# A change to a kernel

A Trainium2 kernel in raw Bass for eight cores. Each change is traced through the code before it is run; then its result is given, and at the end why.

## The inputs

From the reference program:

~~~python
kernel_name = 'mk_adaln_ffn_d4_seqx_r8_904e47'
~~~

The reference program's inputs, by name, type and shape, before any split over the cores:

~~~text
x: float32 [128, 32, 512]
cond_128: float32 [128, 128]
fside_S_0: float32 [32]
L0_cond_W0: float32 [128, 128]
L0_cond_b0: float32 [128]
L0_cond_W1: float32 [128, 128]
L0_cond_b1: float32 [128]
L0_cond_W2: float32 [128, 8]
L0_cond_b2: float32 [8]
L0_cond_weight: float32 [8, 32, 32, 1]
L0_cond_bias_k: float32 [8, 32]
L0_ffn_W: float32 [512, 512]
L0_ffn_bias: float32 [512]
L0_ffn_A: float32 [16, 16, 512]
L0_ffn_Bf: float32 [16, 512, 16]
L0_ffn_coeffs: float32 [16]
L0_ffn_scales: float32 [16]
L1_cond_weight: float32 [32, 8, 9]
L1_cond_c_weight: float32 [32, 128]
L1_ffn_router_w: float32 [4, 512]
L1_ffn_A: float32 [4, 16, 512]
L1_ffn_B: float32 [4, 512, 16]
L2_cond_W0: float32 [128, 128]
L2_cond_b0: float32 [128]
L2_cond_W1: float32 [128, 128]
L2_cond_b1: float32 [128]
L2_cond_W2: float32 [128, 8]
L2_cond_b2: float32 [8]
L2_cond_weight: float32 [8, 32, 32, 1]
L2_cond_bias_k: float32 [8, 32]
L2_ffn_weight: float32 [512, 512]
L2_ffn_bias: float32 [512]
L2_ffn_lora_A: float32 [3, 16, 512]
L2_ffn_lora_B: float32 [3, 512, 16]
L2_ffn_lora_start_indices: int32 [4]
L3_cond_weight: float32 [32, 8, 9]
L3_cond_c_weight: float32 [32, 128]
L3_ffn_inter_w: float32 [512, 2048]
L3_ffn_inter_b: float32 [2048]
L3_ffn_output_w: float32 [2048, 512]
L3_ffn_output_b: float32 [512]
~~~

## The kernel

This version passes the check below. Parts that the changes do not touch are left out, as marked.

~~~python
from contextlib import ExitStack
import numpy as np
import concourse.bass as bass
from concourse import mybir
F32 = mybir.dt.float32
F32R = mybir.dt.float32r
I32 = mybir.dt.int32
ALU = mybir.AluOpType
ACT = mybir.ActivationFunctionType
AXX = mybir.AxisListType.X
CORES = 8
P = 128
B_ALL, C, D = 128, 32, 512
B = B_ALL // CORES
ROWS = B * C
NB = P // C
T = B // NB
S = D // P
HALVES = 2
HR = ROWS // HALVES
HT = T // HALVES
HB = B // HALVES
G = 4
CG = C // G
GR = P // G
GP = G // 2
BP = HB // G
KW = 9
PAD = KW // 2
SHIFTS = 3
# ... lines 31 to 44 left out
W0, W2 = 0, 1
PIECES = 2 + 2 * GROUPS
RAW_SLOTS, SPLIT_SLOTS, HID_SLOTS = 2, 4, 3
def up_piece(g):
    return 2 + 2 * g
def down_piece(g):
    return 3 + 2 * g
# ... lines 52 to 57 left out
FIRST, FIRST_W = columns(
    ("condT", B), ("W0_0", P), ("W0_2", P), ("b0_0", 1), ("b0_2", 1), ("coef", ER), ("scal", ER), ("W1_0", P),
    ("W1_2", P), ("b1_0", 1), ("b1_2", 1), ("W2_0", MK), ("W2_2", MK), ("b2", 2 * MK), ("in_tile", T), ("place", P),
    ("cw1", P), ("cw3", P), ("fside", G))
FIRST_PARTS = {"first": slice(0, FIRST["W2_0"].start), "second": slice(FIRST["W2_0"].start, FIRST["cw1"].start),
               "third": slice(FIRST["cw1"].start, FIRST_W)}
MIXP, MIXP_W = columns(("mask", NB), ("bk0", MK), ("bk2", MK), ("wk0", C * MK), ("ident", P), ("adapter", 1), ("of_tile", T),
# ... lines 65 to 70 left out
BANDS_W = 2 * SHIFTS * GR
# ... lines 72 to 82 left out
def program(nc, a, out):
    with ExitStack() as ctx:
        def sb(name, shape, dt=F32):
            return ctx.enter_context(nc.sbuf_tensor(name, shape, dt))
        def sem(name):
            return ctx.enter_context(nc.semaphore(name))
        def hi_lo(name, shape):
            return {part: sb(f"{name}_{part}", shape, F32R) for part in ("hi", "lo")}
        psum = ctx.enter_context(nc.psum_tensor("psum", [P, 8, 512], F32))
        hid = {part: sb(f"hidden_{part}", [P, HID_SLOTS, ROWS], F32R) for part in ("hi", "lo")}
        act2 = hi_lo("turned", [P, S * ROWS])
        win = sb("windows", [P, B, P + 2])
# ... lines 95 to 98 left out
        raw = sb("piece_raw", [P, RAW_SLOTS, S, D])
        piece_all = {part: [sb(f"piece_{part}{n}", [P, S * (WIDE2 if n == W2 else D)], F32R)
                            for n in range(SPLIT_SLOTS)] for part in ("hi", "lo")}
        res = sb("residual", [P, B * G, S, CG])
        rows_all = sb("rows", [P, T * WIDE2])
        conv_pre = sb("conv_with_context", [P, 2, NB, P])
# ... lines 105 to 109 left out
        bands = sb("bands", [P, 2, SHIFTS, GR])
        ids = sb("ids", [R2, IDS_W], I32)
        conv_all = merge[:, 0:S * ROWS]
        conv = conv_all.rearrange("p (j r) -> p j r", j=S)
# ... lines 114 to 130 left out
        ctxb = sb("context_bias", [P, 2, HALVES, G * BP])
# ... lines 132 to 136 left out
        w2 = {part: tiles[W2][:].rearrange("p (s f) -> p s f", s=S) for part, tiles in piece_all.items()}
# ... lines 138 to 144 left out
        w_sum, a2_sum = sb("chunks_summed", [P, D]), sb("a2_summed", [P, R2])
# ... lines 146 to 151 left out
        bias_rows = hid["hi"][:, 0]
# ... lines 153 to 158 left out
        att_placed, conv_turned = sem("att_placed"), sem("conv_turned")
        spread_done, z0_done, mixed0 = sem("spread_done"), sem("z0_done"), sem("mixed0")
        turned, convolved = sem("turned"), sem("convolved")
# ... lines 162 to 166 left out
        w2_summed, a2_summed = sem("w2_summed"), sem("a2_summed")
        w0_hi, x_hi, win_kept = sem("w0_hi"), sem("x_hi"), sem("win_kept")
        gate_exp, gatedT_hi, sums_kept = sem("gate_exp"), sem("gatedT_hi"), sem("sums_kept")
        x2_hi, z_kept, midT_hi = sem("x2_hi"), sem("z_kept"), sem("midT_hi")
        conv_kept, feat_kept, conv3_hi = sem("conv_kept"), sem("feat_kept"), sem("conv3_hi")
# ... lines 172 to 178 left out
        w0_added, x1_done = sem("w0_added"), sem("x1_done")
        conv_based, gate_shifted, gated_done = sem("conv_based"), sem("gate_shifted"), sem("gated_done")
        att_ready, bias_split, bias_copied = sem("att_ready"), sem("bias_split"), sem("bias_copied")
        gatedT_lo, x2_done, x2_lo = sem("gatedT_lo"), sem("x2_done"), sem("x2_lo")
        midT_masked, midT_lo, x3_done = sem("midT_masked"), sem("midT_lo"), sem("x3_done")
        conv3_lo, hid_lo, out_done, chain = sem("conv3_lo"), sem("hid_lo"), sem("out_done"), sem("vector_chain")
        filled, w0_lo = sem("filled"), sem("w0_lo")
        small_split, pool_chain = sem("small_split"), sem("gpsimd_chain")
        piece_split = sem("piece_split")
        ident = mixp[:, MIXP["ident"]]
        rank_in = [merge[:, MERGE[f"A{e}"]] for e in range(ER)]
        rank_out = [merge[:, MERGE[f"Bf{e}"]] for e in range(ER)]
        scale = first[:, FIRST["coef"]]
        condT = first[:, FIRST["condT"]]
        small_b1 = lora[:, 0:D], {k: v[:, 0:D] for k, v in low2.items()}
        small_b2 = lora[:, D:LORA_W], {k: v[:, D:LORA_W] for k, v in low2.items()}
        small_a2 = (later[:, LATER["A2"]].rearrange("p (s f) -> p s f", s=S), {k: v[:, :, D:] for k, v in w2.items()})
# ... lines 196 to 216 stand in the diff
        turned_bias = psum[:, 3, P:2 * P]
        def sums_ps(s):
            return psum[:, 5, s * SUM_W:(s + 1) * SUM_W]
        def gatedT_ps(h):
            return psum[0:E1 * R, (3, 6)[h], 0:HR]
        def up_ps(f):
            return psum[:, (f + 2) % 4, :]
        def z_ps(t):
            return psum[:, 2 * (t % 2):2 * (t % 2) + 2, 0:WIDE2 // 2]
        def midT_ps(h):
            return psum[0:R2, (7, 0)[h], 0:HR]
        def res_half(h):
            return res[:, h * HB * G:(h + 1) * HB * G].rearrange("p b s c -> p s b c")
        def input_part(v, k, h):
            return v[:].rearrange("p (s b c) -> p s b c", s=S, c=CG)[:, 2 * k:2 * k + 2, h * HB * G:(h + 1) * HB * G]
        def by_group(v):
            return v.rearrange("p (b c) -> p b c", c=CG)
        def piece_part(part, n, q):
            return w2[part][:, q, 0:D] if n == W2 else piece[part][n % SPLIT_SLOTS][:, q]
# ... lines 236 to 239 left out
        def quad(q):
            return slice(q * NB, (q + 1) * NB)
        def bias_diagonal(eng, part):
            return eng.tensor_tensor(
                diag[part].rearrange("p (t f) -> p t f", t=T), ident.unsqueeze(1).to_broadcast([P, T, P]),
                aggb_split[:, 1, ("hi", "lo").index(part)].bitcast(F32).unsqueeze(2).to_broadcast([P, T, P]), ALU.mult)
        def mixing_products(eng, s, layer, ts=slice(0, T)):
            n = ts.stop - ts.start
            return eng.tensor_tensor(
                prod[:, ts], mixp[:, MIXP[f"wk{layer}"]].rearrange("p (o k) -> p o k", o=C).unsqueeze(1)
                .to_broadcast([P, n, C, MK]), att[:, ts, s, :].unsqueeze(2).to_broadcast([P, n, C, MK]), ALU.mult)
        def mixing_matrix(eng, layer, ts=slice(0, T)):
            n = ts.stop - ts.start
            eng.tensor_tensor(
                mix[layer][:, ts].rearrange("p t (r o) -> p t r o", o=C),
                agg[:, ts].unsqueeze(2).to_broadcast([P, n, NB, C]),
                mixp[:, MIXP["mask"]].unsqueeze(1).unsqueeze(3).to_broadcast([P, n, NB, C]), ALU.mult)\
# ... lines 257 to 259 left out
        def _(sp):
            def load(name, dst):
                sp.dma_start(dst, a[name]).then_inc(loaded[name], 16)
            def load_piece(n):
                sp.dma_start(raw[:, n % RAW_SLOTS].rearrange("p s f -> p (s f)"), a["pieces"][n - 1])\
# ... lines 265 to 271 left out
            def load_x(h):
                sp.dma_start(res[:, h * HB * G:(h + 1) * HB * G].rearrange("p b s c -> p (b s c)"), a[f"x{h}"])\
# ... lines 274 to 277 left out
            def load_w0(n):
                sp.dma_start(raw[:, W0, 2 * n:2 * n + 2].rearrange("p s f -> p (s f)"),
# ... lines 280 to 288 left out
            for h in range(HALVES):
# ... lines 290 to 294 left out
            load_piece(W2)
            load("lora", lora[:])
            sp.wait_ge(w0_lo, S)
            load_piece(up_piece(0))
            sp.wait_ge(piece_split, W2)
            sp.wait_ge(w2_summed, 1)
            load_piece(down_piece(0))
# ... lines 302 to 311 left out
        def _(pool):
            link = Links(pool, pool_chain)
            nc.gpsimd.memset(ones, 1.0).then_inc(filled, 1)
            for end in (0, P + 1):
                nc.gpsimd.memset(win[:, :, end:end + 1], 0.0).then_inc(filled, 1)
            nc.gpsimd.memset(midS[:].bitcast(F32), 0.0).then_inc(filled, 1)
            nc.gpsimd.memset(aggb_four[:], 0.0).then_inc(filled, 1)
            nc_sum = nc.gpsimd.tensor_tensor
            def small_low(n, src, parts):
                pool.wait_ge(small_hi, n)
                nc.gpsimd.tensor_tensor(parts["lo"], src, parts["hi"].bitcast(F32), ALU.subtract)\
                    .then_inc(small_split, 1)
            def piece_low(n, chunks=range(S)):
                for q in chunks:
                    pool.wait_ge(piece_hi, S * (n - 1) + q + 1)
                    part = {k: piece_part(k, n, q) for k in piece}
                    last = nc.gpsimd.tensor_tensor(part["lo"], raw[:, n % RAW_SLOTS, q], part["hi"].bitcast(F32),
# ... lines 329 to 333 left out
            nc.gpsimd.tensor_tensor(low_rank["lo"]["A"], rank_in[1], low_rank["hi"]["A"].bitcast(F32),
                                    ALU.subtract).then_inc(a_lo, 1)
            for q in range(S):
                pool.wait_ge(w0_hi, q + 1)
                nc.gpsimd.tensor_tensor(piece["lo"][W0][:, q], raw[:, W0, q], piece["hi"][W0][:, q].bitcast(F32),
                                        ALU.subtract).then_inc(w0_lo, 1)
            pool.wait_ge(mix_ready, HALVES)
            pool.wait_ge(loaded["mix_b"], 16)
            mixing_products(nc.gpsimd, 1, 2).then_inc(prod2_ready, 1)
            pool.wait_ge(bias_split, 1)
            pool.wait_ge(bias_used, 1)
            bias_diagonal(nc.gpsimd, "hi").then_inc(diag_hi, 1)
            bias_diagonal(nc.gpsimd, "lo").then_inc(diag_lo, 1)
            small_low(A2S, *small_a2)
            piece_low(W2)
            a2 = later[:, LATER["A2"]].rearrange("p (s f) -> p s f", s=S)
            link(nc_sum(a2_sum[:], a2[:, 0], a2[:, 1], ALU.add))
# ... lines 351 to 363 stand in the diff
        def _(pe):
            def product(dst, lhsT, rhs, start=True, stop=True):
                return nc.tensor.matmul(dst, lhsT, rhs, start=start, stop=stop)
            TERMS = (("hi", "hi"), ("lo", "hi"), ("hi", "lo"))
            def turned_in(v, h):
                return {k: x[:].rearrange("p (s r) -> p s r", s=S)[:, :, half(h)] for k, x in v.items()}
            def hidden_layer(n, src):
                for s, layer in enumerate((0, 2)):
                    last = product(psum[:, n, s * B:(s + 1) * B], first[:, FIRST[f"W{n}_{layer}"]], src(s))
                last.then_inc(h_done, 1)
            def do_attention():
                pe.wait_ge(loaded["second"], 16)
                pe.wait_ge(h_gelu, 2)
                for s, layer in enumerate((0, 2)):
                    last = product(psum[0:B, 2, s * MK:(s + 1) * MK], h1[:, s, :], first[:, FIRST[f"W2_{layer}"]])
                last.then_inc(att_done, 1)
            def keep_warm(n):
                for _ in range(n):
                    product(psum[:, 7, 0:P], ones, ones)
            def merge_whole(chunks):
                pe.wait_ge(bf_scaled, 1)
                for q in chunks:
                    product(psum[:, 4 + q, :], rank_in[0][:, tile(q)], rank_out[0], True, False)
            def merge_term(n):
                u, v = TERMS[n]
                pe.wait_ge(a_lo if u == "lo" else a_hi, 1)
                pe.wait_ge(bf_lo if v == "lo" else bf_hi, 1)
                for q in range(S):
                    last = product(psum[:, 4 + q, :], low_rank[u]["A"][:, tile(q)], low_rank[v]["Bf"], False, n == 2)
                    if n == 2:
                        last.then_inc(merged, 1)
            def spread_bias2(bank):
                pe.wait_ge(diag_hi, 1)
                product(psum[:, bank, :], ones_r[:], diag["hi"], True, False)
                pe.wait_ge(diag_lo, 1)
                product(psum[:, bank, :], ones_r[:], diag["lo"], False, True).then_inc(spread_done, 1)
            def turn_bias0():
                pe.wait_ge(bias_copied, 1)
                nc.tensor.transpose(turned_bias, aggb_four[:].rearrange("p i f -> p (i f)"), ident)\
                    .then_inc(bias_turned, 1)
            def do_sums(chunks):
                for s in chunks:
                    w = w_sum[:, s * P:(s + 1) * P] if s < S else a2_sum[:]
                    last = product(sums_ps(s)[0:w.shape[1]], w, ones[:, 0:SUM_W])
                if S in chunks:
                    last.then_inc(sums_done, 1)
# ... lines 410 to 422 left out
            product(psum[:, 3, 0:T * 2 * MK], first[0:B, FIRST["place"]],
# ... lines 424 to 430 left out
            def do_mix0(s, h):
                for t in range(HT * h, HT * (h + 1)):
                    last = product(psum[:, s, tile(t)], rows[:, t, tile(s)], mix[0][:, t, :], False, t == T - 1)
                if h == HALVES - 1:
                    last.then_inc(mixed0, 1)
            def do_z0(h, k, n, chunks=range(S)):
                i, j = TERMS[n]
                pe.wait_ge(w0_lo if i == "lo" else w0_hi, k + 1)
                pe.wait_ge(x_lo if j == "lo" else x_hi, k + 1)
                for s in chunks:
                    if k == 0 and n == 0 and s % 2 == 0:
                        pe.wait_ge(w0_added, 2 * h + s // 2 + 1)
                    last = product(bank_pair(h)[:, s, :], piece[i][W0][:, k, tile(s)],
                                   act2[j][:, k * ROWS + h * HR:k * ROWS + (h + 1) * HR],
# ... lines 445 to 476 stand in the diff
                    cw = first[:, FIRST[("cw1", "cw3")[layer]]].rearrange("p (g f) -> p g f", g=G)
                    for g in range(G):
                        for pair in range(G):
                            last = product(psum[GR * pair:GR * (pair + 1), 0, 0:2 * HALVES * G * BP]
                                           .rearrange("p (n h g b) -> p n h g b", n=2, h=HALVES, g=G)[:, layer, :, g, :],
                                           cw[:, g, :],
                                           condT.rearrange("p (h q b) -> p h q b", h=HALVES, q=G)[:, :, pair, :])
                last.then_inc(ctx_done, 1)
            pe.wait_ge(bias_kept, 1)
            for s in range(S):
                rows8 = slice(s * P // S, s * P // S + 2 * T)
                last = product(psum[:, s, :], ones_r[rows8], bias_rows[rows8], True, False)
            last.then_inc(bias_used, 1)
            pe.wait_ge(loaded["xr"], 16)
            for h in range(HALVES):
                pe.wait_ge(mix_ready, h + 1)
                for s in range(S):
                    do_mix0(s, h)
            for k in range(S):
                for n in range(3):
                    do_z0(0, k, n)
            pe.wait_ge(x_lo, S)
            pe.wait_ge(loaded["third"], 16)
# ... lines 500 to 506 stand in the diff
                for n in range(3):
                    do_z0(1, k, n, range(2, S))
                if k == 0:
                    pe.wait_ge(ctx_kept, 1)
                    do_conv(0, 0)
                elif k == 2:
                    do_back(0, 0)
                    do_back(0, 1)
            def do_feat(t):
                pe.wait_ge(conv_kept, GP * (t // HT + 1))
                for j in range(S):
                    for part in range(G):
                        last = product(feat_ps(t // HT)[GR * part:GR * (part + 1), t % HT, :],
                                       conv[:, j, t * P + GR * part:t * P + GR * (part + 1)],
# ... lines 521 to 524 left out
            def do_gated_turn(h):
                pe.wait_ge(gated_done, h + 1)
                for t in range(HT * h, HT * (h + 1)):
                    last = nc.tensor.transpose(gatedT_ps(h)[:, t % HT * P:(t % HT + 1) * P],
                                               gated[:, t].rearrange("p e r -> p (e r)"), ident)
                last.then_inc(gated_turned, 1)
            def do_delta(h):
                pe.wait_ge(gatedT_lo, h + 1)
                for s in range(S):
                    for part in ("hi", "lo"):
                        last = product(bank_pair(h)[:, s, :], low2[part][:, s * P:(s + 1) * P], gatedT[:, half(h)],
                                       part == "hi", part == "lo")
                    if s % 2:
# ... lines 538 to 550 stand in the diff
            do_feat(3)
            def do_z(t, parts=(0, 1)):
                x = turned_in(act2, t // HT)
                if t >= 2:
                    pe.wait_ge(z_kept, t - 1)
                for p in parts:
                    n = 0
                    for terms in (TERMS[:2], TERMS[2:]):
                        for k in range(S):
                            for i, j in terms:
                                pe.wait_ge(x2_lo if j == "lo" else x2_hi, 2 * (t // HT) + k // 2 + 1)
                                last = product(z_ps(t)[:, p, :], x[j][:, k, t % HT * P:(t % HT + 1) * P],
# ... lines 563 to 567 left out
            def do_mid_mix(h):
                pe.wait_ge(z_kept, HT * (h + 1))
                for t in range(HT):
                    last = product(midT_ps(h)[:, t * P:(t + 1) * P], z[:, HT * h + t, D:], mix[2][:, HT * h + t, :])
                last.then_inc(mid_mixed, 1)
            def do_mix2(h, chunks):
                for s in chunks:
                    for t in range(HT):
                        product(bank_pair(h)[:, s, t * P:(t + 1) * P], z[:, HT * h + t, s * P:(s + 1) * P],
                                mix[2][:, HT * h + t, :], s % 2 == 0 and t == 0, False)
            def do_adapters(h):
                pe.wait_ge(midT_lo, h + 1)
                for s in range(S):
                    for part in ("hi", "lo"):
                        last = product(bank_pair(h)[:, s, :], low2[part][:, D + s * P:D + (s + 1) * P],
                                       midS[:, half(h)], False, s % 2 == 1 and part == "lo")
                    if s % 2:
                        last.then_inc(mixed2, 1)
            pe.wait_ge(small_split, A2S)
            pe.wait_ge(piece_split, W2)
            do_z(0)
            do_gated_turn(1)
            pe.wait_ge(feat_kept, HALVES)
# ... lines 591 to 602 stand in the diff
            pe.wait_ge(sums_kept, 1)
            do_mix2(0, range(S - 1))
            do_mid_mix(1)
            do_mix2(0, range(S - 1, S))
            pe.wait_ge(small_split, B2S)
            do_adapters(0)
# ... lines 609 to 618 stand in the diff
            def do_up(f, b0, b1):
                n = 0
                g = up_piece(f // FG)
                w = {k: x[g % SPLIT_SLOTS][:, :, f % FG * P:(f % FG + 1) * P] for k, x in piece.items()}
                v = {k: x[:].rearrange("p (j r) -> p j r", j=S)[:, :, b0 * C:b1 * C] for k, x in act2.items()}
                for i, k in TERMS:
                    if f < 2:
                        pe.wait_ge(conv3_lo if k == "lo" else conv3_hi, GP * (b1 // HB))
                    for j in range(S):
                        last = product(up_ps(f)[:, b0 * C:b1 * C], w[i][:, j, :], v[k][:, j], n == 0, n == 3 * S - 1)
                        n += 1
                return last
            def do_down(f, s):
                g = down_piece(f // FG)
                w = {k: x[g % SPLIT_SLOTS][:, f % FG, s * P:(s + 1) * P] for k, x in piece.items()}
                for n, (i, j) in enumerate(TERMS):
                    last = product(psum[:, 4 + s, :], w[i], hid[j][:, f % HID_SLOTS, :], f == 0 and n == 0,
                                   f == FK - 1 and n == 2)
                return last
            pe.wait_ge(piece_split, up_piece(0))
            pe.wait_ge(conv3_lo, 1)
            do_up(0, 0, HB)
            do_back(1, 2)
            do_back(1, 3)
            pe.wait_ge(conv3_lo, GP)
# ... lines 644 to 646 left out
            for f in range(FK - 2):
                if (f + 2) % FG == 0:
                    pe.wait_ge(piece_split, up_piece((f + 2) // FG))
# ... lines 650 to 652 left out
                if f % FG == 0:
                    pe.wait_ge(piece_split, down_piece(f // FG))
# ... lines 655 to 663 left out
        def _(act):
# ... lines 665 to 667 left out
            def gelu_layer(n):
                act.wait_ge(loaded["first"], 16)
                act.wait_ge(h_done, n + 1)
                for s, layer in enumerate((0, 2)):
                    last = nc.scalar.activation((h0, h1)[n][:, s, :], psum[:, n, s * B:(s + 1) * B], ACT.Gelu,
                                                bias=first[:, FIRST[f"b{n}_{layer}"]])
                last.then_inc(h_gelu, 1)
            def w0_high(q):
                act.wait_ge(w0_added, q + 1)
                nc.scalar.copy(piece["hi"][W0][:, q], raw[:, W0, q]).then_inc(w0_hi, 1)
            def x_high(s):
                act.wait_ge(mixed0, s + 1)
                nc.scalar.copy(act2["hi"][:, s * ROWS:(s + 1) * ROWS], psum[:, s, :]).then_inc(x_hi, 1)
# ... lines 681 to 686 left out
            nc.scalar.copy(low_rank["hi"]["A"], rank_in[1]).then_inc(a_hi, 1)
            def keep_spread2(bank):
                act.wait_ge(spread_done, 1)
                nc.scalar.copy(spread2[:], psum[0:R2, bank, :]).then_inc(spread_kept, 1)
            def keep_sums():
                act.wait_ge(sums_done, 1)
                nc.scalar.copy(sums[:, 0:S], psum[:, 5, 0:S * SUM_W]
                               .rearrange("p (s f) -> p s f", s=S)[:, :, 0])
                nc.scalar.copy(sums[0:R2, S:S + 1], sums_ps(S)[0:R2, 0:1]).then_inc(sums_kept, 1)
            def small_high(name, src, parts):
                act.wait_ge(loaded[name], 16)
                nc.scalar.copy(parts["hi"], src).then_inc(small_hi, 1)
            act.wait_ge(bias_turned, 1)
            for t in range(T):
                last = nc.scalar.activation(bias_rows[:, tile(t)], turned_bias, ACT.Copy,
# ... lines 702 to 709 stand in the diff
            w0_high(3)
# ... lines 711 to 717 stand in the diff
                    act.wait_ge(z0_done, 2 * HALVES)
                elif n == W2 + SPLIT_SLOTS:
                    act.wait_ge(z_done, T)
                elif n > W2 + SPLIT_SLOTS:
                    act.wait_ge(down_done if n % 2 else up_done, FG * ((n - SPLIT_SLOTS - 2) // 2 + 1))
                for q in chunks:
# ... lines 724 to 741 stand in the diff
                    .then_inc(gate_exp, 1)
            def keep_gated(h):
                act.wait_ge(gated_turned, h + 1)
                nc.scalar.copy(gatedT[0:E1 * R, half(h)], gatedT_ps(h)).then_inc(gatedT_hi, 1)
            def split_x2(h):
                for k in range(2):
                    act.wait_ge(x2_done, S * h + 2 * (k + 1))
                    nc.scalar.copy(input_part(act2["hi"], k, h), res_half(h)[:, 2 * k:2 * k + 2]).then_inc(x2_hi, 1)
            def keep_feat(h):
# ... lines 751 to 761 stand in the diff
                act.wait_ge(z_done, t + 1)
                nc.scalar.copy(z[:, t, :].rearrange("p (i f) -> p i f", i=2), z_ps(t)).then_inc(z_kept, 1)
            def split_midT(h):
                act.wait_ge(midT_masked, h + 1)
                nc.scalar.copy(midS[0:R2, half(h)], midT[:, half(h)]).then_inc(midT_hi, 1)
            act.wait_ge(filled, 4)
            keep_gated(1)
            nc.scalar.activation(table_load[:], ones[:, 0:1], ACT.Gelu_apprx_tanh)
# ... lines 770 to 780 stand in the diff
            for q in range(T):
# ... lines 782 to 791 stand in the diff
            for f in range(FK):
                act.wait_ge(up_done, f + 1)
                if f >= 2:
                    act.wait_ge(hid_lo, f - 1)
                nc.scalar.activation(hidden[:, f % 2], up_ps(f), ACT.Gelu_apprx_tanh,
                                     bias=later[:, LATER["interb"]][:, f:f + 1]).then_inc(gelu, 1)
                act.wait_ge(gelu, f + 1)
                if f >= HID_SLOTS:
                    act.wait_ge(down_done, f - HID_SLOTS + 1)
                nc.scalar.copy(hid["hi"][:, f % HID_SLOTS], hidden[:, f % 2]).then_inc(hid_hi, 1)
                if f in later_pieces:
                    piece_high(later_pieces[f])
# ... lines 804 to 808 left out
        def _(dve):
            link = Links(dve, chain)
            dve.wait_ge(loaded["ids"], 16)
            link(nc.vector.tensor_copy(idf[:], ids[:]))
            batch = idf[:, IDS["batch"]]
            for n in range(4):
                start = idf[:, IDS["starts"]][:, n:n + 1]
                link(nc.vector.tensor_scalar(count[:], batch, start, None, ALU.is_ge) if n == 0 else
                     nc.vector.scalar_tensor_tensor(out=count[:], in0=batch, scalar=start, in1=count[:],
                                                    op0=ALU.is_ge, op1=ALU.add))
            dve.wait_ge(loaded["first"], 16)
            link(nc.vector.tensor_tensor(scale, scale, first[:, FIRST["scal"]], ALU.mult))
# ... lines 821 to 824 left out
            def split_rank_out():
                dve.wait_ge(bf_hi, 1)
                nc.vector.scalar_tensor_tensor(out=low_rank["lo"]["Bf"], in0=rank_out[1], scalar=scale[:, 1:2],
                                               in1=low_rank["hi"]["Bf"].bitcast(F32), op0=ALU.mult,
                                               op1=ALU.subtract).then_inc(bf_lo, 1)
            def mixed_biases():
                link(nc.vector.tensor_tensor(
                    bk_prod[:], mixp[:, MIXP["bk0"].start:MIXP["bk2"].stop].rearrange("p (n k) -> p n k", n=2)
                    .unsqueeze(1).to_broadcast([P, T, 2, MK]), att[:], ALU.mult))
                link(nc.vector.tensor_reduce(aggb[:].rearrange("p n t -> p t n"), bk_prod[:], AXX, ALU.add))
                link(nc.vector.tensor_copy(aggb_split[:, :, 0], aggb[:]))
# ... lines 836 to 843 left out
            def add_low_rank(q):
                dve.wait_ge(w0_loaded[q // 2], 16)
                dve.wait_ge(merged, q + 1)
                nc.vector.tensor_tensor(raw[:, W0, q], psum[:, 4 + q, :], raw[:, W0, q], ALU.add).then_inc(w0_added, 1)
            def x_low(s):
                dve.wait_ge(x_hi, s + 1)
                part = slice(s * ROWS, (s + 1) * ROWS)
                nc.vector.tensor_tensor(act2["lo"][:, part], psum[:, s, :], act2["hi"][:, part].bitcast(F32),
# ... lines 852 to 855 left out
            link(nc.vector.tensor_tensor(
                att16[:], psum[0:B, 2, 0:2 * MK].rearrange("p (n k) -> p n k", n=2),
                first[0:B, FIRST["b2"]].rearrange("p (n k) -> p n k", n=2), ALU.add))
            link(nc.vector.tensor_reduce(att_top[:], att16[:], AXX, ALU.max))
# ... lines 860 to 862 left out
            link(nc.vector.tensor_reduce(att_sum[:], att16[:], AXX, ALU.add))
            link(nc.vector.reciprocal(att_sum[:], att_sum[:]))
            link(nc.vector.tensor_tensor(att16[:], att16[:], att_sum[:].unsqueeze(2).to_broadcast([B, 2, MK]),
# ... lines 866 to 871 left out
            nc.vector.tensor_scalar(low_rank["hi"]["Bf"], rank_out[1], scale[:, 1:2], None, ALU.mult)\
                .then_inc(bf_hi, 1)
            dve.wait_ge(att_placed, 1)
            nc.vector.tensor_copy(att[:], psum[:, 3, 0:T * 2 * MK].rearrange("p (t n k) -> p t n k", t=T, n=2))\
# ... lines 876 to 880 left out
            for h in range(HALVES):
                ts = slice(HT * h, HT * (h + 1))
                link(mixing_products(nc.vector, 0, 0, ts))
                link(nc.vector.tensor_reduce(agg[:, ts], prod[:, ts], AXX, ALU.add))
                mixing_matrix(nc.vector, 0, ts)
            link(nc.vector.tensor_scalar(chosen[:], count[:], mixp[0:R2, MIXP["adapter"]], None, ALU.is_equal))
# ... lines 887 to 893 left out
            nc.vector.tensor_tensor(
                ctxb[:].rearrange("p n h (g b) -> p (n h) g b", g=G),
                psum[:, 0, 0:2 * HALVES * G * BP].rearrange("p (n g b) -> p n g b", g=G, b=BP),
                first[:, FIRST["fside"]].unsqueeze(1).unsqueeze(3).to_broadcast([P, 2 * HALVES, G, BP]),
                ALU.add).then_inc(ctx_kept, 1)
            def add_mixed_bias(h):
                for s in range(S):
                    last = nc.vector.scalar_tensor_tensor(
                        out=res_half(h)[:, s], in0=by_group(psum[:, 6, half(h)]),
                        scalar=sums[:, s:s + 1], in1=res_half(h)[:, s], op0=ALU.mult, op1=ALU.add)
                last.then_inc(bias_added, 1)
            def residual(h, s, bias, done):
                nc.vector.scalar_tensor_tensor(out=res_half(h)[:, s], in0=by_group(bank_pair(h)[:, s, :]), scalar=later[:, LATER[bias]][:, s:s + 1],
                                               in1=res_half(h)[:, s], op0=ALU.add, op1=ALU.add).then_inc(done, 1)
            def x1(h, chunks=range(S)):
                dve.wait_ge(loaded[f"x{h}"], 16)
                for s in chunks:
                    dve.wait_ge(z0_done, 2 * h + s // 2 + 1)
                    residual(h, s, "bias0", x1_done)
            def add_context(layer, u):
                h, gp = divmod(u, GP)
# ... lines 915 to 921 stand in the diff
            dve.wait_ge(loaded["later"], 16)
            x1(0)
            dve.wait_ge(prod2_ready, 1)
            nc.vector.tensor_reduce(agg[:], prod, AXX, ALU.add).then_inc(agg2_ready, 1)
            x1(1, range(2))
            add_context(0, 0)
            add_context(0, 1)
            x1(1, range(2, S))
            def gates(h):
                ts = slice(HT * h, HT * (h + 1))
                logit = feat[:, ts, E1 * R:NF1]
# ... lines 933 to 937 left out
                link(nc.vector.tensor_reduce(top[:, ts], logit, AXX, ALU.max))
                nc.vector.tensor_tensor(gate[:, ts], logit, top[:, ts].unsqueeze(2).to_broadcast([P, HT, E1]),
                                        ALU.subtract).then_inc(gate_shifted, 1)
                link(nc.vector.tensor_tensor(
                    ge[:, ts], ge[:, ts], mixp[:, MIXP["lower"]].rearrange("p (e f) -> p e f", e=E1).unsqueeze(1)
                    .to_broadcast([P, HT, E1, E1]), ALU.mult))
                link(nc.vector.tensor_tensor(gt[:, ts], gt[:, ts], ge[:, ts], ALU.max))
                link(nc.vector.tensor_reduce(rank_of[:, ts], gt[:, ts], AXX, ALU.add))
                dve.wait_ge(gate_exp, h + 1)
                link(nc.vector.scalar_tensor_tensor(out=gate[:, ts], in0=rank_of[:, ts], scalar=1.5, in1=gate[:, ts],
                                                    op0=ALU.is_lt, op1=ALU.mult))
                link(nc.vector.tensor_reduce(den[:, ts], gate[:, ts], AXX, ALU.add))
                link(nc.vector.reciprocal(den[:, ts], den[:, ts]))
                link(nc.vector.scalar_tensor_tensor(out=gate[:, ts], in0=gate[:, ts], scalar=LORA1_SCALE,
                                                    in1=den[:, ts].unsqueeze(2).to_broadcast([P, HT, E1]),
                                                    op0=ALU.mult, op1=ALU.mult))
                nc.vector.tensor_tensor(gated[:, ts], feat[:, ts, 0:E1 * R].rearrange("p t (e r) -> p t e r", e=E1),
                                        gate[:, ts].unsqueeze(3).to_broadcast([P, HT, E1, R]), ALU.mult)\
                    .then_inc(gated_done, 1)
            def split_gated(h):
                dve.wait_ge(gatedT_hi, h + 1)
                nc.vector.tensor_tensor(gatedT[E1 * R:P, half(h)], gatedT_ps(h),
                                        gatedT[0:E1 * R, half(h)].bitcast(F32), ALU.subtract).then_inc(gatedT_lo, 1)
            def x2(h):
                for s in range(S):
                    dve.wait_ge(delta, 2 * h + s // 2 + 1)
                    nc.vector.tensor_tensor(res_half(h)[:, s], by_group(bank_pair(h)[:, s, :]), res_half(h)[:, s],
                                            ALU.add).then_inc(x2_done, 1)
                for k in range(2):
                    dve.wait_ge(x2_hi, 2 * h + k + 1)
                    nc.vector.tensor_tensor(input_part(act2["lo"], k, h), res_half(h)[:, 2 * k:2 * k + 2],
# ... lines 969 to 976 stand in the diff
            split_gated(1)
            x2(1)
            def mask_mid(h):
                dve.wait_ge(mid_mixed, h + 1)
                link(nc.vector.scalar_tensor_tensor(out=midT[:, half(h)], in0=spread2[:, half(h)],
                                                    scalar=sums[0:R2, S:S + 1], in1=midT_ps(h), op0=ALU.mult,
                                                    op1=ALU.add))
                nc.vector.tensor_tensor(midT[:, half(h)].rearrange("p (b o) -> p b o", o=C),
                                        midT[:, half(h)].rearrange("p (b o) -> p b o", o=C),
                                        chosen[:, h * HB:(h + 1) * HB].unsqueeze(2).to_broadcast([R2, HB, C]),
                                        ALU.mult).then_inc(midT_masked, 1)
# ... lines 988 to 991 left out
            def x3(h):
                for s in range(S):
                    dve.wait_ge(mixed2, 2 * h + s // 2 + 1)
                    residual(h, s, "bias2", x3_done)
            dve.wait_ge(sums_kept, 1)
            dve.wait_ge(spread_kept, 1)
            mask_mid(0)
            add_mixed_bias(0)
            split_mid(0)
            add_mixed_bias(1)
            mask_mid(1)
            dve.wait_ge(bias_added, HALVES)
            x3(0)
            split_mid(1)
            x3(1)
            add_context(1, 0)
# ... lines 1008 to 1014 stand in the diff
            add_context(1, 2)
            add_context(1, 3)
            split_conv(2)
            split_conv(3)
            for f in range(FK):
                dve.wait_ge(hid_hi, f + 1)
                slot = f % HID_SLOTS
                nc.vector.tensor_tensor(hid["lo"][:, slot], hidden[:, f % 2], hid["hi"][:, slot].bitcast(F32),
                                        ALU.subtract).then_inc(hid_lo, 1)
            def store_ready(s):
                nc.vector.scalar_tensor_tensor(out=by_group(rows[:, s]), in0=by_group(psum[:, 4 + s]),
                                               scalar=later[:, LATER["outb"]][:, s:s + 1], in1=res[:, :, s],
                                               op0=ALU.add, op1=ALU.add).then_inc(out_done, 1)
# ... lines 1028 to 1032 left out
def shared_inputs(i):
# ... lines 1034 to 1037 left out
    for n in (0, 1):
        for layer in (0, 2):
            f[f"b{n}_{layer}"] = i[f"L{layer}_cond_b{n}"].reshape(P, 1)
    f["b2"] = np.tile(np.concatenate([i["L0_cond_b2"], i["L2_cond_b2"]]), (P, 1))
    part = np.arange(P)
    f["cw1"], f["cw3"] = (np.tile(i[f"L{n}_cond_c_weight"].T.reshape(P, G, 1, CG), (1, 1, S, 1)) for n in (1, 3))
    f["fside"] = np.tile(i["fside_S_0"].reshape(G, CG).T, (P // CG, 1))
    f["in_tile"] = (part[:, None] // NB == np.arange(T)).astype(np.float32)
    f["place"] = (part[:, None] % NB == part // C).astype(np.float32)
    m = {"mask": (part[:, None] // C == np.arange(NB)).astype(np.float32), "ident": np.eye(P, dtype=np.float32),
# ... lines 1048 to 1050 left out
    for n in (0, 2):
        m[f"bk{n}"] = np.tile(i[f"L{n}_cond_bias_k"].T, (NB, 1))
        m[f"wk{n}"] = np.tile(i[f"L{n}_cond_weight"][..., 0].transpose(2, 1, 0).reshape(C, C * MK), (NB, 1))
# ... lines 1054 to 1070 left out
    bands = np.zeros((G, S, CG, 2, SHIFTS, S, CG), np.float32)
    for n, layer in enumerate((1, 3)):
        w = i[f"L{layer}_cond_weight"]
        for s in range(S):
            for d in range(SHIFTS):
                for j in range(S):
                    tap = S * (d - 1) + s - j + PAD
                    if 0 <= tap < KW:
                        for grp in range(G):
                            bands[grp, s, :, n, d, j] = w[grp * CG:(grp + 1) * CG, :, tap].T
# ... lines 1081 to 1092 left out
def core_inputs(i, shared, core):
# ... lines 1094 to 1106 left out
    got["xr"] = x.reshape(T, NB, C, P, S).transpose(1, 2, 0, 4, 3).reshape(P, T * D)
    for h in range(HALVES):
        got[f"x{h}"] = x[h * HB:(h + 1) * HB].reshape(HB, G, CG, P, S).transpose(3, 0, 1, 4, 2).reshape(P, S * HR)
# ... lines 1110 to 1124 left out
~~~

## The check

Each version is built for the chip and then run in the instruction-level simulator with its race detector on. The run must end, and the outputs must be finite and agree with the reference within bounds. A version can fail by a data race, a semaphore race, a deadlock, NaN or inf, wrong values, a read of memory that it has not written, or a refusal by the build. The simulator fills memory that was never written with NaN and refuses most reads of bytes that still belong to an earlier tile. The race detector takes semaphore waits and drains, with what follows from them, as order. Queue order serves between TensorE's matmuls and transposes, except in the row-tile case below; on another engine it does not order a compute instruction's write after an earlier compute instruction's read, whatever the distance. It also counts as data races, when nothing orders them, two engines on one PSUM bank and 32-partition quadrant, reads included; two matmuls from different row tiles of one tiling mode into one bank and quadrant; and two Pool instructions in which different Q7 cores both read or both write the same 16 partitions, the cores being counted from each operand's start partition. A wait on an engine's compute instruction covers its earlier compute instructions. Most reads of SBUF or PSUM bytes last written under another tensor's name are refused, padding included.

## Change 1, to the kernel above

~~~diff
--- before.py
+++ after.py
@@ -196,21 +196,23 @@
         A2S, B1S, B2S = 1, 2, 3
         def bank_pair(h):
             return psum[:, 4 + 2 * h:6 + 2 * h, :].rearrange("p k (s r) -> p (k s) r", s=S // 2)
-        def win_ps(q):
-            return psum[:, (q + 2) % T, :].rearrange("p (b m) -> p b m", b=NB)
-        def conv_bank(h, g):
-            return ((0, 1, 4, 5), (4, 5, 6, 7))[h][g]
-        def conv_ps(h, gp):
-            first_bank = conv_bank(h, 2 * gp)
+        def win_ps(layer, q):
+            return psum[:, ((2, 3, 0, 1), (2, 3, 2, 3))[layer][q], :].rearrange("p (b m) -> p b m", b=NB)
+        def conv_bank(layer, h, g):
+            return ((0, 1, 4, 5), (4, 5, 6, 7) if layer == 0 else (0, 1, 4, 5))[h][g]
+        def conv_ps(layer, h, gp):
+            first_bank = conv_bank(layer, h, 2 * gp)
             return psum[:, first_bank:first_bank + 2, 0:BP * P].rearrange("p g (b m) -> p g b m", b=BP)
         def conv_base(gp):
             return conv_pre[:, gp].rearrange("p (g b) m -> p g b m", g=2)
         def feat_ps(h):
             return psum[:, 2, 0:HT * NF1].rearrange("p (t f) -> p t f", t=HT)
-        def back_ps(u):
-            return psum[:, (u + 2) % T, :].rearrange("p (s b c) -> p s b c", s=S, c=2 * CG)
-        def back_part(u, g, b):
-            return psum[:, (u + 2) % T, :].rearrange("p (s q b g o) -> p q s b g o", s=S, q=G, b=BP, g=2)[:, :, :, b, g, :]
+        def back_bank(layer, u):
+            return psum[:, ((2, 3, 0, 1), (6, 7, 6, 7))[layer][u], :]
+        def back_ps(layer, u):
+            return back_bank(layer, u).rearrange("p (s b c) -> p s b c", s=S, c=2 * CG)
+        def back_part(layer, u, g, b):
+            return back_bank(layer, u).rearrange("p (s q b g o) -> p q s b g o", s=S, q=G, b=BP, g=2)[:, :, :, b, g, :]
         def tokens_of(v, u):
             h, gp = divmod(u, GP)
             return v.rearrange("p (s h b c) -> p h s b c", s=S, h=HALVES, c=C)[:, h, :, :, 2 * CG * gp:2 * CG * (gp + 1)]
@@ -351,13 +353,15 @@
             link(nc_sum(a2_sum[:], a2_sum[:], a2[:, 2], ALU.add))
             nc_sum(a2_sum[:], a2_sum[:], a2[:, 3], ALU.add).then_inc(a2_summed, 1)
             small_low(B1S, *small_b1)
+            pool.wait_ge(gated_done, 1)
+            link(nc_sum(w_sum[:], raw[:, W2, 0], raw[:, W2, 1], ALU.add))
+            link(nc_sum(w_sum[:], w_sum[:], raw[:, W2, 2], ALU.add))
+            nc_sum(w_sum[:], w_sum[:], raw[:, W2, 3], ALU.add).then_inc(w2_summed, 1)
             pool.wait_ge(gated_done, HALVES)
             pool.wait_ge(agg2_ready, 1)
             mixing_matrix(nc.gpsimd, 2)
-            link(nc_sum(w_sum[:], raw[:, W2, 0], raw[:, W2, 1], ALU.add))
-            link(nc_sum(w_sum[:], w_sum[:], raw[:, W2, 2], ALU.add))
-            nc_sum(w_sum[:], w_sum[:], raw[:, W2, 3], ALU.add).then_inc(w2_summed, 1)
             small_low(B2S, *small_b2)
+            pool.wait_ge(x2_lo, 2 * HALVES)
             for n in range(up_piece(0), PIECES):
                 piece_low(n)
         @block.tensor
@@ -445,32 +449,33 @@
                                    k == 0 and n == 0 and s % 2 == 0, k == S - 1 and n == 2 and s % 2 == 1)
                     if k == S - 1 and n == 2 and s % 2:
                         last.then_inc(z0_done, 1)
-            def do_turn(h, ready):
-                pe.wait_ge(ready, S * (h + 1))
-                if h:
-                    pe.wait_ge(conv_based, GP if ready is x1_done else T + GP)
+            def do_turn(layer, h):
+                pe.wait_ge((x1_done, x3_done)[layer], S * (h + 1))
+                if h and layer == 0:
+                    pe.wait_ge(conv_based, GP)
                 for b in range(h * HB, (h + 1) * HB):
-                    last = nc.tensor.transpose(win_ps(b // NB)[:, b % NB, :], res[:, b * G:(b + 1) * G].rearrange("p g s c -> p (g s c)"),
+                    last = nc.tensor.transpose(win_ps(layer, b // NB)[:, b % NB, :], res[:, b * G:(b + 1) * G].rearrange("p g s c -> p (g s c)"),
                                                ident)
                     if b % NB == NB - 1:
                         last.then_inc(turned, 1)
-            def do_conv(layer, h):
+            def do_conv(layer, h, shifts=range(SHIFTS)):
                 pe.wait_ge(win_kept, T * layer + HT * (h + 1))
-                for d in range(SHIFTS):
+                for d in shifts:
                     for g in range(G):
                         rows = slice(GR * g, GR * (g + 1))
                         for pair in range(G):
                             b = h * HB + BP * pair
-                            last = product(psum[GR * pair:GR * (pair + 1), conv_bank(h, g), 0:BP * P]
+                            last = product(psum[GR * pair:GR * (pair + 1), conv_bank(layer, h, g), 0:BP * P]
                                            .rearrange("p (b m) -> p b m", b=BP),
                                            bands[rows, layer, d, :], win[rows, b:b + BP, d:d + P],
                                            d == 0, d == SHIFTS - 1)
-                last.then_inc(convolved, 1)
+                if SHIFTS - 1 in shifts:
+                    last.then_inc(convolved, 1)
             def do_back(layer, u):
                 pe.wait_ge(conv_based, T * layer + u + 1)
                 for g in range(2):
                     for b in range(BP):
-                        last = nc.tensor.transpose(back_part(u, g, b), conv_base(u % GP)[:, g, b], ident)
+                        last = nc.tensor.transpose(back_part(layer, u, g, b), conv_base(u % GP)[:, g, b], ident)
                 last.then_inc(conv_turned, 1)
             def do_context():
                 for layer in range(2):
@@ -500,7 +505,7 @@
             do_context()
             for k in range(S):
                 if k == S - 1:
-                    do_turn(0, x1_done)
+                    do_turn(0, 0)
                 for n in range(3):
                     do_z0(1, k, n, range(2))
             for k in range(S):
@@ -538,13 +543,14 @@
                         last.then_inc(delta, 1)
             pe.wait_ge(loaded["later"], 16)
             do_feat(0)
-            do_turn(1, x1_done)
             do_feat(1)
-            do_conv(0, 1)
+            do_turn(0, 1)
+            do_conv(0, 1, range(2))
             do_gated_turn(0)
-            do_back(0, 2)
+            do_conv(0, 1, range(2, SHIFTS))
             pe.wait_ge(small_split, B1S)
             do_delta(0)
+            do_back(0, 2)
             do_back(0, 3)
             pe.wait_ge(feat_kept, 1)
             do_feat(2)
@@ -591,12 +597,13 @@
             do_z(1, (0,))
             do_delta(1)
             do_z(1, (1,))
+            pe.wait_ge(w2_summed, 1)
+            pe.wait_ge(a2_summed, 1)
+            pe.wait_ge(x2_done, S)
+            do_sums(range(S + 1))
             do_z(2)
             pe.wait_ge(x2_done, 2 * S)
             spread_bias2(6)
-            pe.wait_ge(w2_summed, 1)
-            pe.wait_ge(a2_summed, 1)
-            do_sums(range(S + 1))
             pe.wait_ge(mix_ready, HALVES + 1)
             do_mid_mix(0)
             do_z(3)
@@ -609,10 +616,10 @@
             pe.wait_ge(bias_added, HALVES)
             pe.wait_ge(spread_kept, 1)
             do_mix2(1, range(S))
-            do_turn(0, x3_done)
+            do_turn(1, 0)
             do_adapters(1)
             do_conv(1, 0)
-            do_turn(1, x3_done)
+            do_turn(1, 1)
             do_back(1, 0)
             do_back(1, 1)
             do_conv(1, 1)
@@ -702,8 +709,8 @@
                                             scale=mixp[:, MIXP["of_tile"]][:, t:t + 1])
             last.then_inc(bias_kept, 1)
             w0_high(0)
+            x_high(0)
             w0_high(1)
-            x_high(0)
             w0_high(2)
             x_high(1)
             x_high(2)
@@ -711,7 +718,7 @@
             x_high(3)
             def keep_win(layer, q):
                 act.wait_ge(turned, T * layer + q + 1)
-                nc.scalar.copy(win[:, quad(q), 1:P + 1], win_ps(q)).then_inc(win_kept, 1)
+                nc.scalar.copy(win[:, quad(q), 1:P + 1], win_ps(layer, q)).then_inc(win_kept, 1)
             def piece_high(n, chunks=range(S)):
                 act.wait_ge(piece_loaded[n % RAW_SLOTS], 16 * ((n + 1) // RAW_SLOTS))
                 if n == W0 + SPLIT_SLOTS:
@@ -724,18 +731,16 @@
                     nc.scalar.copy(piece_part("hi", n, q), raw[:, n % RAW_SLOTS, q]).then_inc(piece_hi, 1)
             def keep_conv(u):
                 act.wait_ge(conv_turned, u + 1)
-                nc.scalar.copy(tokens_of(conv_all, u), back_ps(u)).then_inc(conv_kept, 1)
+                nc.scalar.copy(tokens_of(conv_all, u), back_ps(0, u)).then_inc(conv_kept, 1)
             small_high("later", *small_a2)
             act.wait_ge(filled, 3)
             keep_win(0, 0)
             keep_win(0, 1)
             piece_high(W2)
             small_high("lora", *small_b1)
+            piece_high(up_piece(0), range(3))
             keep_conv(0)
             keep_conv(1)
-            piece_high(up_piece(0), range(3))
-            keep_win(0, 2)
-            keep_win(0, 3)
             def exp_gates(h):
                 act.wait_ge(gate_shifted, h + 1)
                 nc.scalar.activation(gate[:, HT * h:HT * (h + 1)], gate[:, HT * h:HT * (h + 1)], ACT.Exp)\
@@ -751,11 +756,13 @@
                 act.wait_ge(feat_done, h + 1)
                 nc.scalar.copy(feat[:, HT * h:HT * (h + 1), :], feat_ps(h)).then_inc(feat_kept, 1)
             keep_feat(0)
+            keep_win(0, 2)
+            keep_win(0, 3)
             exp_gates(0)
             keep_gated(0)
             keep_conv(2)
+            keep_conv(3)
             split_x2(0)
-            keep_conv(3)
             keep_feat(1)
             exp_gates(1)
             def keep_z(t):
@@ -770,11 +777,13 @@
             keep_z(0)
             split_x2(1)
             keep_z(1)
+            keep_sums()
             small_high("lora", *small_b2)
             piece_high(up_piece(0), range(3, S))
+            piece_high(down_piece(0), range(2))
             keep_z(2)
             keep_spread2(6)
-            keep_sums()
+            piece_high(down_piece(0), range(2, S))
             split_midT(0)
             keep_z(3)
             split_midT(1)
@@ -782,10 +791,9 @@
                 keep_win(1, q)
             def conv3_high(u):
                 act.wait_ge(conv_turned, T + u + 1)
-                nc.scalar.copy(tokens_of(act2["hi"][:], u), back_ps(u)).then_inc(conv3_hi, 1)
+                nc.scalar.copy(tokens_of(act2["hi"][:], u), back_ps(1, u)).then_inc(conv3_hi, 1)
             for u in range(T):
                 conv3_high(u)
-            piece_high(down_piece(0))
             piece_high(up_piece(1))
             piece_high(down_piece(1))
             later_pieces = {FG: up_piece(2), FG + 2: down_piece(2), 2 * FG: up_piece(3), 2 * FG + 2: down_piece(3)}
@@ -915,7 +923,7 @@
                 dve.wait_ge(convolved, HALVES * layer + h + 1)
                 if T * layer + u >= 2:
                     dve.wait_ge(conv_turned, T * layer + u - 1)
-                nc.vector.tensor_tensor(conv_base(gp), conv_ps(h, gp),
+                nc.vector.tensor_tensor(conv_base(gp), conv_ps(layer, h, gp),
                                         ctxb[:, layer, h, 2 * BP * gp:2 * BP * (gp + 1)]
                                         .rearrange("p (g b) -> p g b", g=2).unsqueeze(3).to_broadcast([P, 2, BP, P]),
                                         ALU.add).then_inc(conv_based, 1)
@@ -969,8 +977,8 @@
                                             input_part(act2["hi"], k, h).bitcast(F32), ALU.subtract).then_inc(x2_lo, 1)
             dve.wait_ge(loaded["mix_b"], 16)
             gates(0)
+            split_gated(0)
             add_context(0, 2)
-            split_gated(0)
             add_context(0, 3)
             x2(0)
             gates(1)
@@ -1008,7 +1016,7 @@
             add_context(1, 1)
             def split_conv(u):
                 dve.wait_ge(conv3_hi, u + 1)
-                nc.vector.tensor_tensor(tokens_of(act2["lo"][:], u), back_ps(u),
+                nc.vector.tensor_tensor(tokens_of(act2["lo"][:], u), back_ps(1, u),
                                         tokens_of(act2["hi"][:], u).bitcast(F32), ALU.subtract).then_inc(conv3_lo, 1)
             split_conv(0)
             split_conv(1)
~~~

### Trace

1. Hunks in order.
   - PSUM helpers take `layer`. `win_ps`: banks (2,3,0,1) / (2,3,2,3). `conv_bank` for layer 1, h=1: 0,1,4,5. `back_bank`: (2,3,0,1) / (6,7,6,7).
   - Pool: the `w_sum` chain moves before `mixing_matrix`, behind `gated_done >= 1`; a new wait `x2_lo >= 4` precedes the piece loop.
   - PE: `do_turn(layer, h)` loses its `conv_based` wait in layer 1; `do_conv` takes `shifts`; `do_turn(0,1)`, `do_conv(0,1)`, `do_back(0,2)` and `do_sums` move.
   - ACT: `x_high(0)`, `keep_win(0,2..3)`, `keep_conv`, `keep_sums` and `piece_high` of pieces 2 and 3 move.
   - DVE: `split_gated(0)` goes before `add_context(0,2)`.

2. Layer 0 banks. The old `(q+2)%T` gives 2,3,0,1, the same as the new tuple. `conv_bank(0,…)` is also unchanged: h=0 0,1,4,5; h=1 4,5,6,7. Layer 0 differs only in order.

3. PE layer 0 order is now feat(0), feat(1), turn(0,1), conv(0,1) d=0,1, gated_turn(0), conv d=2, delta(0), back(0,2), back(0,3), feat(2). `do_turn(0,1)` writes banks 0,1, last used by `do_conv(0,0)` and read by `add_context(0,0..1)`. The wait `conv_based >= GP` = 2 covers both. Feat uses bank 2, formerly the target of window 0 and back 0; `conv_kept >= GP` = 2 closes it.

4. ACT against PE in layer 0. ACT runs keep_conv(0), keep_conv(1), keep_feat(0), keep_win(0,2), keep_win(0,3), exp_gates(0), keep_gated(0). keep_feat(0) needs `feat_done` 1, from do_feat(0) and do_feat(1), which precede the turn. keep_win then needs `turned` 3 and 4, and conv waits for `win_kept` 4. Does `win` get overwritten while conv(0,0) reads it? Quads 2,3 are batches 8..15; conv(0,0) reads 0..7. No overlap.

5. Does conv(0,1) in banks 4..7 meet live data? x1(0) reads pair 0 (banks 4,5) and x1(1) pair 1 (6,7). The turn waits `x1_done >= 8`, so both are done. conv(0,0) in banks 4,5 was read by add_context(0,1), under `conv_based` 2. conv(0,1) finishes in d=2, after gated_turn(0).

   gated_turn(0) writes bank 3, columns 0..HR-1. Bank 3 held back(0,1), read by keep_conv(1), under `conv_kept` 2. Its `gated_done >= 1` needs gates(0): DVE waits `gate_exp` 1, ACT's exp_gates(0) after keep_win(0,3), already produced. No cycle. The interleaved matmul to bank 3 leaves the accumulation bits in 4..7 alone, because the Trainium skill's PSUM page limits a start's clearing to its own bank and quadrants.

6. delta(0) writes banks 4,5. Who reads them before? conv_bank(0,1,0..1) = 4,5 is read by add_context(0,2). DVE now runs gates(0), split_gated(0), add_context(0,2), add_context(0,3), x2(0). do_delta(0) waits only `gatedT_lo >= 1`, which split_gated(0) raises.
   - Before: add_context(0,2) preceded split_gated(0), so `gatedT_lo` 1 implied that banks 4,5 had been read.
   - After: split_gated(0) is first. PE may start delta(0) as soon as it lands, while add_context(0,2) is still to read 4,5.
   
   Is another PE wait between? The printed order is `do_conv(0, 1, range(2, SHIFTS))`, `pe.wait_ge(small_split, B1S)`, `do_delta(0)`, whose first line is `pe.wait_ge(gatedT_lo, h + 1)`; do_back(0,2), which carries `conv_based >= 3`, comes after it.

7. Test it further: could add_context(0,2) be finished through other means? It waits `convolved >= 2`, raised by conv(0,1) d=2, which PE issues after gated_turn(0). split_gated(0) waits `gatedT_hi` 1, from ACT after `gated_turned` 1.

   `small_split >= B1S` = 2: Pool's small_low(B1S) comes before its `gated_done` wait and says nothing about add_context. Nothing in gatedT_lo, small_split or PE's own queue depends on add_context(0,2), which needs the conv that PE has just issued.

   The opening of do_delta is printed whole. The lines that matter in add_context stand in the diff: waits `convolved`, `conv_turned`, then the read.

8. Concrete consequence. delta's first matmul (s=0, part "hi", start true) writes bank 4, and s=2,3 write bank 5 (bank_pair(0)[:, s] is bank 4 + s//2). add_context(0,2), u=2: h=1, gp=0, conv_ps(0,1,0) starts at bank conv_bank(0,1,0) = 4 and reads banks 4 and 5 over all quadrants. PE overwrites them while DVE reads, or before. It also waits `conv_turned >= 1`, long met.

   So the write and the read are unordered: an access conflict on one bank and quadrant, the collision that the Trainium skill's PSUM page names, and probably wrong conv values. When delta(0) issues, conv d=2 has just ended and gatedT_lo may be set, so the overlap is likely.

9. Does it deadlock as well? DVE: add_context(0,3) waits `conv_turned >= 2`, met. x2(0) waits `delta`. PE's back(0,2) waits `conv_based` 3. No cycle here. add_context(0,3) reads banks 6,7; delta(0) does not touch them.

10. Remaining places. ACT keep_conv(2), keep_conv(3), split_x2(0): back(0,2), back(0,3) write banks 0,1 after `conv_based` 3 and 4, and the windows there were copied, since conv waited for them. keep_conv(3) before split_x2(0) needs only back(0,3). Fine.

    do_sums in bank 5 sits behind `x2_done >= S`, so delta(0) has been read; it also follows z(1), in banks 2,3. spread_bias2(6) keeps `x2_done` 8. Moving keep_sums ahead of keep_z(2) matches PE.

    Pool's `x2_lo >= 4` needs x2(1), which needs delta(1), issued before PE's wait `w2_summed`; Pool raises `w2_summed` earlier. mixing_matrix also precedes it. No cycle seen.

    Layer 1: conv(1,1) banks 0,1,4,5 follow back(1,0), back(1,1), whose `conv_based` waits 5 and 6 cover add_context(1,0..1). Turn(1,1) reuses 2,3, freed by `win_kept` 6 in do_conv(1,0). back(1,0..1) in 6,7 come after turn(1,1), which waits `x3_done` 8. back(1,2) in bank 6 must follow split_conv(0); `conv3_lo >= 1` precedes it, and back(1,3) comes right after it with only `conv_based` 8: DVE issues split_conv(1) before add_context(1,3), which orders it.

11. Weighing. The layer 1 remap, the sums move and the Pool wait close. The open place is do_delta(0) on banks 4,5 against add_context(0,2): the only wait between them, `gatedT_lo >= 1`, now fires before the read. The race detector should report this PE write against the DVE read; wrong values would be the later symptom. The forecast is a data race.

Verdict before the run: it fails with a data race (chance of passing: 4 in 100).

### Result

The version failed with a data race.

~~~text
PsumBankConflict: PSUM bank conflict (core 0): PE WRITE(psum) and the earlier DVE READ(psum) both use PSUM bank 4, partitions 0-31, and nothing orders them: the earlier instruction is DVE instruction #63 and engine PE is only synchronized with DVE instructions through #62.
Prior Instruction I-1982 : DVE TensorTensor wait:S[conv_turned]>=1 out=[dt.float32@conv_with_context_set:[[1024, 128], [1, 512]]] in=[dt.float32@psum_set+2048:[[4096, 128], [512, 2], [1, 256]], dt.float32@context_bias_set+8:[[32, 128], [1, 4], [0, 128]]] op=AluOpType.add  update:S[conv_based]++1
Current Instruction I-666 :  PE Matmult wait:S[gatedT_lo]>=1 out=[dt.float32@psum_set+2048:[[4096, 128], [1, 256]]] in=[dt.float32r@gatedT_set:[[512, 128], [1, 256]], dt.float32r@lora_out_hi_set:[[1024, 128], [1, 128]]] start_tensor_calc=True stop_tensor_calc=False tile_size=(128, 128) tile_position=(0, 0) 
~~~

## Trying a fix

Step 6 found this: PE I-666, first matmul of `do_delta(0)`, waits only `gatedT_lo` 1, covering DVE #62; #63 is `add_context(0, 2)` reading bank 4. PE needs `conv_based` 3 before that matmul; a wait there keeps the early `split_gated(0)`.

~~~diff
--- before.py
+++ after.py
@@ -550,4 +550,5 @@
             do_conv(0, 1, range(2, SHIFTS))
             pe.wait_ge(small_split, B1S)
+            pe.wait_ge(conv_based, GP + 1)
             do_delta(0)
             do_back(0, 2)
~~~

`GP + 1` is 3, the count raised by `add_context(0, 2)`, so its reads of banks 4 and 5 end before `do_delta(0)` writes. That read needs `convolved` 2 and `conv_turned` 1, both issued earlier on PE, so no cycle arises. Banks 6 and 7 stay covered by `do_back(0, 3)`. The main risk is a second fault in buffers whose aliases are left out, such as the piece slots that ACT now fills earlier. Chance of passing: 88 in 100.

The patched version passed the check.

The pass confirms that waiting for `conv_based` 3 orders `add_context(0, 2)` before `do_delta(0)` and closes no cycle; the patched version was not run on a chip. The patch cures the fault and keeps `split_gated(0)` early; `do_delta(0)` now waits for that read, as it must, since both use banks 4 and 5. The forecast's risk over aliased piece slots rested on left-out lines, and the check reported none.

## Why change 1 failed

The rule comes from the message and the Trainium skill's PSUM page: two engines on one bank and quadrant must be ordered. In the kernel before the change two things did this: `add_context(0, 2)` stood before `split_gated(0)` on DVE, and `do_back(0, 2)`, with its own wait, stood before `do_delta(0)` on PE. A chip could be harmed too, by a `PSUM_COLLISION` or by sums overwritten before they are read.

The trace in hindsight. The forecast of a data race was right, and steps 6 to 8 decided it. Step 3 is false where it says of banks 0,1 "read by add_context(0,0..1)": `add_context(0, 0)` alone reads them, and `add_context(0, 1)` reads 4 and 5; the wait for `conv_based` 2 still covers it. Step 10 is false where it leaves back(1,3) "with only `conv_based` 8": `do_up(0, 0, HB)`, which stands before `do_back(1, 2)`, already waits for `conv3_lo` `GP` = 2, so `split_conv(1)` is covered directly; its conclusion holds. The patched version's pass settles the simulator's view of the moved sums, the Pool wait and the layer 1 banks, which it keeps. No verdict step rested on left-out lines.

To carry over. When instructions are reordered on one engine, list for each semaphore increment the earlier instructions it used to cover, and check whether a waiting engine reuses a PSUM bank, or any other buffer, that a now later instruction still uses. When instructions are reordered on the waiting engine, check also which waits an instruction now stands ahead of.
